# A change to a kernel

A Trainium2 kernel in Tile for eight cores. Each change is traced through the code before it is run; then its result is given, and at the end why.

## The inputs

From the reference program:

~~~python
kernel_name = 'mk_seq_postln_d2_jaxref_r8_36e66a'
~~~

The reference program's inputs, by name, type and shape, before any split over the cores:

~~~text
L0_attn_x: bfloat16 [4, 512, 512]
L0_attn_Wqkv: bfloat16 [512, 384]
L0_attn_bqkv: bfloat16 [384]
L0_attn_Wo: bfloat16 [128, 512]
L0_attn_bo: bfloat16 [512]
L0_ffn_gate_w: bfloat16 [2048, 512]
L0_ffn_gate_scale: bfloat16 [2048, 1]
L0_ffn_up_w: bfloat16 [2048, 512]
L0_ffn_up_scale: bfloat16 [2048, 1]
L0_ffn_down_w: bfloat16 [512, 2048]
L0_ffn_down_scale: bfloat16 [512, 1]
L1_attn_Wqkv: bfloat16 [512, 384]
L1_attn_bqkv: bfloat16 [384]
L1_attn_Wo: bfloat16 [128, 512]
L1_attn_bo: bfloat16 [512]
L1_ffn_w1: bfloat16 [1376, 512]
L1_ffn_w2: bfloat16 [1376, 512]
L1_ffn_w3: bfloat16 [512, 1376]
~~~

## The kernel

This version passes the check below.

~~~python
import math
import concourse.bass as bass
from concourse import mybir
from concourse.masks import make_identity
A = mybir.AluOpType
AF = mybir.ActivationFunctionType
AX = mybir.AxisListType
BF = mybir.dt.bfloat16
F32 = mybir.dt.float32
I16 = mybir.dt.int16
I32 = mybir.dt.int32
EIGHT = ("core_a", "core_b", "hbm")
NF4 = [-1.0, -0.6961928009986877, -0.5250730514526367, -0.39491748809814453, -0.28444138169288635,
       -0.18477343022823334, -0.09105003625154495, 0.0, 0.07958029955625534, 0.16093020141124725,
       0.24611230194568634, 0.33791524171829224, 0.44070982933044434, 0.5626170039176941,
       0.7229568362236023, 1.0]
BOUNDS = [(a + b) * 0.5 for a, b in zip(NF4[:-1], NF4[1:])]
NSCALE = 32766.0
def _bf(v):
    import numpy as np
    u = np.array([v], np.float32).view(np.uint32).astype(np.uint64)
    u = ((u + 0x7FFF + ((u >> 16) & 1)) >> 16) << 16
    return float(u.astype(np.uint32).view(np.float32)[0])
def _chain(codes):
    steps, acc = [], 0.0
    for c in codes:
        d = _bf(_bf(c) - acc)
        steps.append(d)
        acc = _bf(acc + d)
    return steps
def input_shard_spec():
    return {
        "L0_attn_x": (("core_a", "core_b"), None, None),
        "L0_ffn_gate_w": (EIGHT, None),
        "L0_ffn_gate_scale": (EIGHT, None),
        "L0_ffn_up_w": (EIGHT, None),
        "L0_ffn_up_scale": (EIGHT, None),
        "L0_ffn_down_w": (None, EIGHT),
        "L1_ffn_w1": (None, EIGHT),
        "L1_ffn_w2": (None, EIGHT),
        "L1_ffn_w3": (EIGHT, None),
    }
def kernel(tc, ins, outs):
    nc = tc.nc
    E = mybir.EngineType
    pid = nc.partition_id()
    with tc.sbuf_pool(name="cst", bufs=1) as cp, tc.sbuf_pool(name="wk", bufs=2) as wk, tc.sbuf_pool(name="hp", bufs=1) as hp, \
            tc.psum_pool(name="ps", bufs=2) as ps, \
            tc.manual_schedule(engines={E.PE, E.Activation, E.DVE, E.Pool, E.SP}):
        _body(tc, nc, pid, ins, outs, cp, wk, hp, ps)
def _body(tc, nc, pid, ins, outs, cp, wk, hp, ps):
    V, S, P, T = nc.vector, nc.scalar, nc.gpsimd, nc.tensor
    half2 = (pid % 2) * 2
    pair0 = (pid // 2) * 2
    out = outs[0][:, :, :].rearrange("b s d -> (b s) d")
    G = [list(range(8))]
    SC = 1.0 / math.sqrt(128.0)
    def ct(shape, dt, name):
        return cp.tile(shape, dt, name=name)
    def bank(tag, dt=F32):
        return ps.tile([128, 512] if dt == F32 else [128, 1024], dt, name=tag, tag=tag)
    xa = ct([128, 4, 512], BF, "xa")
    x_d = ins["L0_attn_x"][0, :, :].rearrange("(h p j) c -> p h (j c)", h=2, p=128, j=2)
    gw = ct([128, 2, 512], BF, "gw")
    uw = ct([128, 2, 512], BF, "uw")
    dw = ct([128, 4, 256], BF, "dw")
    wqkv = [ct([128, 4, 384], BF, f"wqkv{l}") for l in range(2)]
    wo = [ct([128, 512], BF, f"wo{l}") for l in range(2)]
    bqkv = [ct([128, 3], BF, f"bqkv{l}") for l in range(2)]
    bob = [ct([128, 512], BF, f"bob{l}") for l in range(2)]
    gsc = ct([128, 3, 4], BF, "gsc")
    nf = ct([128, 33, 64], BF, "nf")
    part = ct([128, 3], F32, "part")
    pall = ct([128, 8, 3], F32, "pall")
    guT = [ct([128, 2, 4, 128], BF, f"guT{j}") for j in range(2)]
    guA = [ct([128, 8, 2, 4, 128], BF, f"guA{j}") for j in range(2)]
    dT = ct([128, 2, 512], BF, "dT")
    dA = ct([128, 8, 2, 512], BF, "dA")
    w12T = ct([128, 1376], BF, "w12T")
    w12A = ct([128, 8, 1376], BF, "w12A")
    w3A = ct([128, 8, 11, 64], BF, "w3A")
    kv = ct([128, 512], BF, "kv")
    kvA = ct([128, 8, 512], BF, "kvA")
    yo = [ct([128, 512], BF, f"yo{i}") for i in range(2)]
    g0 = guA[0][:].rearrange("p r m c h -> p (r m c h)")
    yA = [g0[:, 4096 * i:4096 * (i + 1)].rearrange("p (r d) -> p r d", r=8) for i in range(2)]
    shared = [pall, guA[0], guA[1], dA, w12A, w3A, kvA]
    with tc.collective(replica_groups=G, shared_outs=[t[:] for t in shared], sems=9) as cc:
        P.memset(nf[:, 10:11, :], 0.0)
        P.memset(nf[:, 21:22, :], 0.0)
        P.memset(nf[:, 32:33, :], 0.0)
        P.memset(gsc[:, 0:2, 2:4], 0.0)
        w3T = ct([128, 11, 64], BF, "w3T")
        P.memset(w3T[96:128, 10, :], 0.0)
        mhalf = ct([128, 1], F32, "mhalf")
        P.memset(mhalf[:], -0.5)
        ident = ct([128, 128], BF, "ident")
        make_identity(nc, ident[:])
        ones = ct([128, 128], F32, "ones")
        P.memset(ones[:], 1.0)
        bqf = [ct([128, 3], F32, f"bqf{l}") for l in range(2)]
        sp = ct([128, 3, 4], F32, "sp")
        sn = ct([128, 3, 4], F32, "sn")
        def load_wqkv(l):
            nc.sync.dma_start(out=wqkv[l][:], in_=ins[f"L{l}_attn_Wqkv"][:, :].rearrange("(k p) f -> p k f", p=128))
        def load_wo(l):
            nc.sync.dma_start(out=wo[l][:], in_=ins[f"L{l}_attn_Wo"][:, :])
            nc.sync.dma_start(out=bob[l][:], in_=ins[f"L{l}_attn_bo"][:].unsqueeze(0).to_broadcast([128, 512]))
        def load_b(l, eng):
            with nc.allow_non_contiguous_dma(reason="small bias"):
                eng.dma_start(out=bqkv[l][:], in_=ins[f"L{l}_attn_bqkv"][:].rearrange("(k p) -> p k", p=128))
        nc.sync.dma_start(out=gw[:], in_=ins["L0_ffn_gate_w"][:, :].rearrange("(j p) d -> p j d", p=128))
        nc.sync.dma_start(out=uw[:], in_=ins["L0_ffn_up_w"][:, :].rearrange("(j p) d -> p j d", p=128))
        nc.sync.dma_start(out=dw[:], in_=ins["L0_ffn_down_w"][:, :].rearrange("(b p) h -> p b h", p=128))
        nc.sync.dma_start(out=xa[:].rearrange("p (h j) c -> p h (j c)", h=2), in_=x_d)
        load_wqkv(0)
        with nc.allow_non_contiguous_dma(reason="small scales"):
            S.dma_start(out=gsc[:, 0, 0:2], in_=ins["L0_ffn_gate_scale"][:, :].rearrange("(j p) o -> p (j o)", p=128))
            S.dma_start(out=gsc[:, 1, 0:2], in_=ins["L0_ffn_up_scale"][:, :].rearrange("(j p) o -> p (j o)", p=128))
            S.dma_start(out=gsc[:, 2, 0:4], in_=ins["L0_ffn_down_scale"][:, :].rearrange("(j p) o -> p (j o)", p=128))
        load_b(0, S)
        load_wo(0)
        for w, key in ((0, "L1_ffn_w1"), (1, "L1_ffn_w2")):
            src = ins[key][:, :]
            nc.sync.dma_start(out=nf[:, 11 * w:11 * w + 10, :], in_=src[0:1280, :].rearrange("(p t) d -> p t d", t=10))
            nc.sync.dma_start(out=nf[0:96, 11 * w + 10, :], in_=src[1280:1376, :])
        w3f = ins["L1_ffn_w3"][:, :].rearrange("(pr two) h -> pr (two h)", two=2)
        for g in range(4):
            n = min(704, 2752 - 704 * g)
            nc.sync.dma_start(out=nf[32 * g:32 * g + 32, 22:33, :].rearrange("p a b -> p (a b)")[:, 0:n],
                              in_=w3f[:, 704 * g:704 * g + n])
        load_b(1, nc.sync)
        load_wqkv(1)
        load_wo(1)
        def evac_bias(dst, src, bias, eng):
            if eng == "s":
                S.activation(out=dst, in_=src, func=AF.Identity, bias=bias)
            else:
                V.tensor_scalar(out=dst, in0=src, scalar1=bias, scalar2=None, op0=A.add)
        def copy(dst, src, eng):
            if eng == "s":
                S.activation(out=dst, in_=src, func=AF.Copy)
            else:
                V.tensor_copy(dst, src)
        sems = list(cc.sems)
        def bcast(dst, src, rep, sizes=None):
            s = sems.pop(0)
            inc = cc.remote_dma_broadcast_einops(dst, src, remote_sem=s, repeat=rep, sizes=sizes)
            cc.wait_inc(s, inc, acquire=[dst])
        def nf4(b0, finish):
            nb, N = 11, 704
            src = nf[:, b0:b0 + nb, :]
            am = wk.tile([128, 11], F32, name="am")
            V.tensor_reduce(out=am[:], in_=src, axis=AX.X, op=A.max, apply_absolute_value=True)
            rc = wk.tile([128, 11], F32, name="rc")
            V.tensor_scalar(out=rc[:], in0=am[:], scalar1=1e-30, scalar2=1.0 / NSCALE, op0=A.max, op1=A.mult)
            rv = wk.tile([128, 11], F32, name="rv")
            V.reciprocal(rv[:], rc[:])
            yield 950
            ni = wk.tile([128, 704], I16, name="ni")
            V.tensor_tensor(out=ni[:].rearrange("p (a b) -> p a b", b=64), in0=src,
                            in1=rv[:].unsqueeze(2).to_broadcast([128, nb, 64]), op=A.mult)
            yield 800
            neg = list(zip(range(6, -1, -1), _chain(NF4[6::-1])))
            pos = list(zip(range(7, 15), _chain(NF4[8:])))
            nacc = pacc = None
            for k in range(8):
                if k < 7:
                    i, d = neg[k]
                    t = wk.tile([128, 704], BF, name="nt", bufs=5)
                    V.tensor_scalar(out=t[:], in0=ni[:], scalar1=BOUNDS[i] * NSCALE, scalar2=d, op0=A.is_le, op1=A.mult)
                    if nacc is None:
                        nacc = t
                    else:
                        a2 = wk.tile([128, 704], BF, name="na")
                        P.tensor_tensor(out=a2[:], in0=nacc[:], in1=t[:], op=A.add)
                        nacc = a2
                    yield 255
                i, d = pos[k]
                t = wk.tile([128, 704], BF, name="pa") if pacc is None else wk.tile([128, 704], BF, name="pt", bufs=1)
                V.tensor_scalar(out=t[:], in0=ni[:], scalar1=BOUNDS[i] * NSCALE, scalar2=d, op0=A.is_gt, op1=A.mult)
                if pacc is None:
                    pacc = t
                else:
                    a2 = wk.tile([128, 704], BF, name="pa")
                    V.tensor_tensor(out=a2[:], in0=pacc[:], in1=t[:], op=A.add)
                    pacc = a2
                yield 690
            yield 0
            finish(pacc, nacc, am)
            yield 1300
        def join(dst, pacc, nacc, am):
            sm = wk.tile([128, 704], BF, name="nsum", bufs=1)
            V.tensor_tensor(out=sm[:], in0=pacc[:], in1=nacc[:], op=A.add)
            V.tensor_tensor(out=dst, in0=sm[:].rearrange("p (a b) -> p a b", b=64),
                            in1=am[:].unsqueeze(2).to_broadcast([128, 11, 64]), op=A.mult)
        w12q = ct([128, 11, 2, 64], BF, "w12q")
        w3q = ct([128, 11, 64], BF, "w3q")
        w3o = ct([64, 1376], BF, "w3o")
        def finish12():
            for t0 in (0, 8):
                n = min(8, 11 - t0)
                pt = bank("tp", BF)
                cols = 0
                for t in range(t0, t0 + n):
                    r = 128 if t < 10 else 96
                    T.transpose(pt[:, cols:cols + r], w12q[0:r, t, :, :].rearrange("p a b -> p (a b)"), ident[0:r, 0:r])
                    cols += r
                S.activation(out=w12T[:, t0 * 128:t0 * 128 + cols], in_=pt[:, 0:cols], func=AF.Copy)
            bcast(w12A[:], w12T[:], "R (i q) f -> S (R q) i f", {"i": 8, "q": 16})
        def scatter3():
            w3qf = w3q[:].rearrange("p a b -> p (a b)")
            for g, f0, n, odd, h0 in ((0, 0, 704, 0, 0), (1, 0, 672, 0, 704), (1, 672, 32, 1, 0), (2, 0, 704, 1, 32), (3, 0, 640, 1, 736)):
                nc.sync.dma_start(out=w3o[odd:64:2, h0:h0 + n], in_=w3qf[32 * g:32 * g + 32, f0:f0 + n])
        def finish3():
            pt = bank("tp", BF)
            w3p = w3o[:, 0:1280].rearrange("o (p t) -> o t p", t=10)
            for t in range(11):
                if t < 10:
                    T.transpose(pt[:, t * 64:(t + 1) * 64], w3p[:, t, :], ident[0:64, 0:64])
                else:
                    T.transpose(pt[0:96, t * 64:(t + 1) * 64], w3o[:, 1280:1376], ident[0:64, 0:64])
            S.activation(out=w3T[:, 0:10, :].rearrange("p a b -> p (a b)"), in_=pt[:, 0:640], func=AF.Copy)
            S.activation(out=w3T[0:96, 10, :], in_=pt[0:96, 640:704], func=AF.Copy)
            bcast(w3A[:].rearrange("p r t o -> p r (t o)"), w3T[:].rearrange("p t o -> p (t o)"), "R p f -> S p R f")
        def nf4_all():
            yield from nf4(0, lambda p, n, a: join(w12q[:, :, 0, :], p, n, a))
            yield from nf4(11, lambda p, n, a: join(w12q[:, :, 1, :], p, n, a))
            finish12()
            yield 10
            yield from nf4(22, lambda p, n, a: join(w3q[:], p, n, a))
            scatter3()
            yield 4000
            finish3()
            yield 10
        gen = nf4_all()
        def fill(budget):
            while budget > 0:
                c = next(gen, None)
                if c is None:
                    return
                budget -= c
        scr = hp.tile([128, 1024], BF, name="da")
        S.activation(out=scr[:], in_=gw[:].rearrange("p a b -> p (a b)"), func=AF.Abs, accum_out=part[:, 0:1])
        V.tensor_reduce(out=part[:, 1:2], in_=uw[:].rearrange("p a b -> p (a b)"), axis=AX.X, op=A.add,
                        apply_absolute_value=True)
        scr2 = hp.tile([128, 1024], BF, name="db")
        S.activation(out=scr2[:], in_=dw[:].rearrange("p a b -> p (a b)"), func=AF.Abs, accum_out=part[:, 2:3])
        bcast(pall[:].rearrange("p r k -> p r k"), part[:], "R p k -> S p R k")
        V.tensor_copy(sp[:], gsc[:])
        V.tensor_scalar(out=sn[:], in0=gsc[:], scalar1=-1.0, scalar2=None, op0=A.mult)
        V.tensor_copy(bqf[0][:], bqkv[0][:])
        xT = ct([128, 4, 512], BF, "xT")
        for cpair in range(2):
            pt = bank("tp", BF)
            for ci in range(2):
                c = cpair * 2 + ci
                for k in range(4):
                    T.transpose(pt[:, ci * 512 + k * 128: ci * 512 + (k + 1) * 128], xa[:, k, c * 128:(c + 1) * 128], ident[:])
            copy(xT[:, cpair * 2:cpair * 2 + 2, :].rearrange("p a b -> p (a b)"), pt[:], "vs"[cpair])
        red = ct([128, 3], F32, "red")
        V.tensor_reduce(out=red[:], in_=pall[:].rearrange("p r k -> p k r"), axis=AX.X, op=A.add)
        tp = bank("o")
        T.matmul(tp[:, 0:3], lhsT=ones[:], rhs=red[:], start=True, stop=True)
        thr = ct([128, 2, 3], F32, "thr")
        k7 = 0.7 / (2048.0 * 512.0)
        V.tensor_scalar(out=thr[:, 0, :], in0=tp[:, 0:3], scalar1=k7, scalar2=None, op0=A.mult)
        V.tensor_scalar(out=thr[:, 1, :], in0=tp[:, 0:3], scalar1=-k7, scalar2=None, op0=A.mult)
        def ternary(dst_p, dst_n, src, m, col):
            V.tensor_scalar(out=dst_p, in0=src, scalar1=thr[:, 0, m:m + 1], scalar2=sp[:, m, col:col + 1], op0=A.is_gt, op1=A.mult)
            V.tensor_scalar(out=dst_n, in0=src, scalar1=thr[:, 1, m:m + 1], scalar2=sn[:, m, col:col + 1], op0=A.is_lt, op1=A.mult)
        def gu_piece(j):
            for m, w in ((0, gw), (1, uw)):
                a = wk.tile([128, 512], BF, name="ta")
                b = wk.tile([128, 512], BF, name="tb")
                ternary(a[:], b[:], w[:, j, :], m, j)
                pt = bank("tp")
                for c in range(4):
                    T.matmul(pt[:, c * 128:(c + 1) * 128], lhsT=a[:, c * 128:(c + 1) * 128], rhs=ident[:], start=True, stop=False)
                    T.matmul(pt[:, c * 128:(c + 1) * 128], lhsT=b[:, c * 128:(c + 1) * 128], rhs=ident[:], start=False, stop=True)
                S.activation(out=guT[j][:, m, :, :].rearrange("p a b -> p (a b)"), in_=pt[:], func=AF.Copy)
            bcast(guA[j][:].rearrange("p r m c h -> p r (m c h)"), guT[j][:].rearrange("p m c h -> p (m c h)"),
                  "R p f -> S p R f")
        def d_piece():
            da = hp.tile([128, 4, 256], BF, name="da")
            db = hp.tile([128, 4, 256], BF, name="db")
            for b4 in range(4):
                ternary(da[:, b4, :], db[:, b4, :], dw[:, b4, :], 2, b4)
            for j in range(2):
                pt = bank("tp")
                for b4 in range(4):
                    T.matmul(pt[:, b4 * 128:(b4 + 1) * 128], lhsT=da[:, b4, j * 128:(j + 1) * 128], rhs=ident[:], start=True, stop=False)
                    T.matmul(pt[:, b4 * 128:(b4 + 1) * 128], lhsT=db[:, b4, j * 128:(j + 1) * 128], rhs=ident[:], start=False, stop=True)
                S.activation(out=dT[:, j, :], in_=pt[:], func=AF.Copy)
            bcast(dA[:].rearrange("p r j o -> p r (j o)"), dT[:].rearrange("p j o -> p (j o)"), "R p f -> S p R f")
        def bias_row(l):
            bp = bank("o")
            T.matmul(bp[:], lhsT=bqkv[l][:, 2:3].to_broadcast([128, 128]), rhs=wo[l][:], start=True, stop=True)
            b = ct([128, 512], F32, f"bo{l}")
            V.tensor_tensor(out=b[:], in0=bp[:], in1=bob[l][:], op=A.add)
            return b
        def scores(l, i, keys):
            sc = bank("o")
            T.matmul(sc[:], lhsT=QT[l][:, i * 128:(i + 1) * 128], rhs=keys, start=True, stop=True)
            nm = wk.tile([128, 1], F32, name=f"nm{i}")
            mx = wk.tile([128, 1], F32, name=f"mx{i}")
            V.tensor_reduce(out=mx[:], in_=sc[:], axis=AX.X, op=A.max)
            V.tensor_scalar(out=nm[:], in0=mx[:], scalar1=-SC, scalar2=None, op0=A.mult)
            pr = hp.tile([128, 512], BF, name=f"pr{i}")
            sm = wk.tile([128, 1], F32, name=f"sm{i}")
            S.activation(out=pr[:], in_=sc[:], func=AF.Exp, bias=nm[:], scale=SC, accum_out=sm[:])
            return pr, sm
        def probsT(pr, i, eng):
            pt = bank("tp", BF)
            for k in range(4):
                T.transpose(pt[:, k * 128:(k + 1) * 128], pr[:, k * 128:(k + 1) * 128], ident[:])
            pT = hp.tile([128, 4, 128], BF, name=f"pT{i}")
            copy(pT[:].rearrange("p a b -> p (a b)"), pt[:, 0:512], eng)
            return pT
        def pv_wo(l, i, pT, vals, eng):
            op = bank("u")
            for k in range(4):
                T.matmul(op[:, 0:128], lhsT=vals(k), rhs=pT[:, k, :], start=k == 0, stop=k == 3)
            oT = wk.tile([128, 128], BF, name=f"oT{i}")
            copy(oT[:], op[:, 0:128], eng)
            wp = bank("g")
            T.matmul(wp[:], lhsT=oT[:], rhs=wo[l][:], start=True, stop=True)
            return wp
        def residual(wp, sm, xb, i):
            ri = wk.tile([128, 1], F32, name=f"ri{i}")
            V.reciprocal(ri[:], sm[:])
            y = hp.tile([128, 512], F32, name=f"y{i}")
            V.scalar_tensor_tensor(out=y[:], in0=wp[:], scalar=ri[:], in1=xb[:, i, :], op0=A.mult, op1=A.add)
            return y
        def layernorm(y, dst, i, view=lambda a: a):
            st = wk.tile([128, 6], F32, name=f"st{i}")
            V.bn_stats(out=st[:], in_=y[:])
            mv = wk.tile([128, 2], F32, name=f"mv{i}")
            V.bn_aggr(out=mv[:], in_=st[:])
            ve = wk.tile([128, 1], F32, name=f"ve{i}")
            V.tensor_scalar(out=ve[:], in0=mv[:, 1:2], scalar1=1e-5, scalar2=None, op0=A.add)
            rs = wk.tile([128, 1], F32, name=f"rs{i}")
            P.tensor_tensor(out=rs[:], in0=ve[:], in1=mhalf[:], op=A.pow)
            V.tensor_scalar(out=dst, in0=view(y[:]), scalar1=mv[:, 0:1], scalar2=rs[:], op0=A.subtract, op1=A.mult)
        def transposed(src, dst, i, eng):
            pt = bank("tp", BF)
            for c in range(4):
                T.transpose(pt[:, c * 128:(c + 1) * 128], src[:, c * 128:(c + 1) * 128], ident[:])
            copy(dst[:, :, i * 128:(i + 1) * 128], pt[:, 0:512].rearrange("p (a b) -> p a b", a=4), eng)
        def gate_up(tiles, gl, ul, xTt, hid, n0=0, nt=256, budget=0):
            gp, up = bank("g"), bank("u")
            rows = tiles[0][1]
            for dstp, wl in ((gp, gl), (up, ul)):
                for n, (t, _) in enumerate(tiles):
                    for c in range(4):
                        T.matmul(dstp[0:rows, n * nt:(n + 1) * nt], lhsT=wl(t, c, rows), rhs=xTt[:, c, n0:n0 + nt],
                                 start=c == 0, stop=c == 3)
            N = len(tiles) * nt
            sg = wk.tile([128, 512], BF, name="sg")
            S.activation(out=sg[0:rows, 0:N], in_=gp[0:rows, 0:N], func=AF.Silu)
            t = tiles[0][0]
            V.tensor_tensor(out=hid[0:rows, t:t + len(tiles), n0:n0 + nt], in0=up[0:rows, 0:N].rearrange("p (a b) -> p a b", b=nt),
                            in1=sg[0:rows, 0:N].rearrange("p (a b) -> p a b", b=nt), op=A.mult)
            fill(budget)
        KT = ct([128, 512], BF, "KT0")
        QT = [ct([128, 256], BF, f"QT{l}") for l in range(2)]
        V0 = ct([128, 4, 128], BF, "V0")
        kp = bank("g")
        for c in range(4):
            T.matmul(kp[:], lhsT=wqkv[0][:, c, 128:256], rhs=xT[:, c, :], start=c == 0, stop=c == 3)
        evac_bias(KT[:], kp[:], bqf[0][:, 1:2], "s")
        qp = bank("u")
        for c in range(4):
            T.matmul(qp[:], lhsT=wqkv[0][:, c, 0:128], rhs=xT[:, c, :], start=c == 0, stop=c == 3)
        gu_piece(0)
        V.tensor_scalar(out=QT[0][:].rearrange("p (a b) -> p a b", a=2), in0=qp[:].rearrange("p (a b) -> p a b", a=4)[:, bass.ds(half2, 2), :],
                        scalar1=bqf[0][:, 0:1], scalar2=None, op0=A.add)
        gu_piece(1)
        vp = bank("g")
        for k in range(4):
            for c in range(4):
                T.matmul(vp[:, k * 128:(k + 1) * 128], lhsT=xT[:, c, k * 128:(k + 1) * 128],
                         rhs=wqkv[0][:, c, 256:384], start=c == 0, stop=c == 3)
        S.activation(out=V0[:].rearrange("p a b -> p (a b)"), in_=vp[:], func=AF.Copy)
        bo0 = bias_row(0)
        pr0, sm0 = scores(0, 0, KT[:])
        pr1, sm1 = scores(0, 1, KT[:])
        xb = hp.tile([128, 2, 512], F32, name="xb", tag="xb")
        P.tensor_tensor(out=xb[:], in0=xa[:, bass.ds(half2, 2), :], in1=bo0[:].unsqueeze(1).to_broadcast([128, 2, 512]), op=A.add)
        pT0 = probsT(pr0, 0, "v")
        pT1 = probsT(pr1, 1, "s")
        wp0 = pv_wo(0, 0, pT0, lambda k: V0[:, k, :], "v")
        wp1 = pv_wo(0, 1, pT1, lambda k: V0[:, k, :], "s")
        x1 = ct([128, 2, 512], BF, "x1")
        x1T = hp.tile([128, 4, 256], BF, name="x1T", tag="xTt")
        y0 = residual(wp0, sm0, xb, 0)
        layernorm(y0, x1[:, 0, :], 0)
        transposed(x1[:, 0, :], x1T, 0, "s")
        hid = hp.tile([128, 16, 256], BF, name="hid", tag="hid")
        def gu0(j, i):
            for t in (8 * j, 8 * j + 4):
                gate_up([(t + k, 128) for k in range(4)], lambda t, c, r: guA[t // 8][:, t % 8, 0, c, :],
                        lambda t, c, r: guA[t // 8][:, t % 8, 1, c, :], x1T, hid, n0=i * 128, nt=128, budget=1450)
        gu0(0, 0)
        y1 = residual(wp1, sm1, xb, 1)
        layernorm(y1, x1[:, 1, :], 1)
        transposed(x1[:, 1, :], x1T, 1, "s")
        d_piece()
        gu0(0, 1)
        gu0(1, 0)
        gu0(1, 1)
        V.tensor_copy(bqf[1][:], bqkv[1][:])
        x2 = ct([128, 2, 512], BF, "x2")
        x2T = hp.tile([128, 4, 256], BF, name="x2T", tag="xTt")
        kvb = {}
        def down0(i):
            dp = bank("o")
            for t in range(16):
                T.matmul(dp[:], lhsT=hid[:, t, i * 128:(i + 1) * 128], rhs=dA[:, t % 8, t // 8, :], start=t == 0, stop=t == 15)
            return dp
        def ln2(dp, i):
            y = hp.tile([128, 512], F32, name=f"y{i}")
            V.tensor_tensor(out=y[:], in0=dp[:], in1=x1[:, i, :], op=A.add)
            layernorm(y, x2[:, i, :], i)
        def kv_proj(i):
            s = slice(i * 128, (i + 1) * 128)
            kp = bank("g")
            for c in range(4):
                T.matmul(kp[:, 0:128], lhsT=wqkv[1][:, c, 128:256], rhs=x2T[:, c, s], start=c == 0, stop=c == 3)
            evac_bias(kv[:, s], kp[:, 0:128], bqf[1][:, 1:2], "s")
            vp = bank("u")
            for c in range(4):
                T.matmul(vp[:, 0:128], lhsT=x2T[:, c, s], rhs=wqkv[1][:, c, 256:384], start=c == 0, stop=c == 3)
            copy(kv[:, 256 + i * 128:384 + i * 128], vp[:, 0:128], "v")
        def q_proj(i):
            s = slice(i * 128, (i + 1) * 128)
            qp = bank("g")
            for c in range(4):
                T.matmul(qp[:, 0:128], lhsT=wqkv[1][:, c, 0:128], rhs=x2T[:, c, s], start=c == 0, stop=c == 3)
            evac_bias(QT[1][:, s], qp[:, 0:128], bqf[1][:, 0:1], "s")
        fill(1500)
        dp0 = down0(0)
        bo1 = bias_row(1)
        dp1 = down0(1)
        fill(1500)
        ln2(dp0, 0)
        fill(1500)
        transposed(x2[:, 0, :], x2T, 0, "s")
        kv_proj(0)
        q_proj(0)
        xb1 = hp.tile([128, 2, 512], F32, name="xb1", tag="xb")
        P.tensor_tensor(out=xb1[:, 0, :], in0=x2[:, 0, :], in1=bo1[:], op=A.add)
        ln2(dp1, 1)
        transposed(x2[:, 1, :], x2T, 1, "s")
        kv_proj(1)
        bcast(kvA[:], kv[:], "R p f -> S p R f")
        q_proj(1)
        P.tensor_tensor(out=xb1[:, 1, :], in0=x2[:, 1, :], in1=bo1[:], op=A.add)
        fill(2500)
        kvp = ct([128, 2, 512], BF, "kvp")
        V.tensor_copy(kvp[:], kvA[:, bass.ds(pair0, 2), :])
        keys = kvp[:, :, 0:256]
        vals = lambda k: kvp[:, k // 2, 256 + (k % 2) * 128:384 + (k % 2) * 128]
        pr0, sm0 = scores(1, 0, keys)
        pr1, sm1 = scores(1, 1, keys)
        pT0 = probsT(pr0, 0, "v")
        pT1 = probsT(pr1, 1, "s")
        wp0 = pv_wo(1, 0, pT0, vals, "v")
        wp1 = pv_wo(1, 1, pT1, vals, "s")
        x3 = ct([128, 2, 4, 8, 16], BF, "x3")
        x3T = hp.tile([128, 4, 256], BF, name="x3T", tag="xTt")
        p3 = lambda a: a.rearrange("p (R j q) -> p R j q", R=8, j=4)
        hid1 = hp.tile([128, 11, 256], BF, name="hid1", tag="hid")
        y0 = residual(wp0, sm0, xb1, 0)
        layernorm(y0, x3[:, 0].rearrange("p j R q -> p R j q"), 0, p3)
        transposed(x3[:, 0].rearrange("p j R q -> p (j R q)"), x3T, 0, "s")
        y1 = residual(wp1, sm1, xb1, 1)
        layernorm(y1, x3[:, 1].rearrange("p j R q -> p R j q"), 1, p3)
        def gu1(i):
            for tl in ([(t, 128) for t in range(0, 4)], [(t, 128) for t in range(4, 8)], [(8, 128), (9, 128)], [(10, 96)]):
                gate_up(tl, lambda t, c, r: w12A[:, c, t * 128:t * 128 + r], lambda t, c, r: w12A[:, 4 + c, t * 128:t * 128 + r],
                        x3T, hid1, n0=i * 128, nt=128, budget=600 if i == 0 else 0)
        outv = out.rearrange("(r p j) d -> p r j d", r=8, p=128, j=2)
        def down1(i):
            dp = bank("o")
            for t in range(11):
                r = 128 if t < 10 else 96
                T.matmul(dp[:], lhsT=hid1[0:r, t, i * 128:(i + 1) * 128], rhs=w3A[0:r, :, t, :], start=t == 0, stop=t == 10)
            y = hp.tile([128, 512], F32, name=f"y{i}")
            V.tensor_tensor(out=p3(y[:]), in0=p3(dp[:]), in1=x3[:, i].rearrange("p j R q -> p R j q"), op=A.add)
            layernorm(y, yo[i][:], i)
            bcast(yA[i], yo[i][:], "R p f -> S p R f")
            nc.sync.dma_start(out=outv[:, :, i, :], in_=yA[i])
        gu1(0)
        transposed(x3[:, 1].rearrange("p j R q -> p (j R q)"), x3T, 1, "s")
        fill(100000)
        gu1(1)
        down1(0)
        down1(1)
~~~

## The check

Each version is built for the chip and then run in the instruction-level simulator with its race detector on. The run must end, and the outputs must be finite and agree with the reference within bounds. A version can fail by a data race, a semaphore race, a deadlock, NaN or inf, wrong values, a read of memory that it has not written, or a refusal by the build. The simulator fills memory that was never written with NaN and refuses most reads of bytes that still belong to an earlier tile. Tile gives a tile its slot at its first write; tiles of one tag take their slots in the order in which the code first writes them, while other ready work may be reordered; a deadlock over slots is found when the kernel is built.

## Change 1, to the kernel above

~~~diff
--- before.py
+++ after.py
@@ -50,7 +50,7 @@
         _body(tc, nc, pid, ins, outs, cp, wk, hp, ps)
 def _body(tc, nc, pid, ins, outs, cp, wk, hp, ps):
     V, S, P, T = nc.vector, nc.scalar, nc.gpsimd, nc.tensor
-    half2 = (pid % 2) * 2
+    half = nc.sync.snap(nc.sync.partition_id() % 2) if hasattr(nc.sync, "snap") else nc.sync.partition_id() % 2
     pair0 = (pid // 2) * 2
     out = outs[0][:, :, :].rearrange("b s d -> (b s) d")
     G = [list(range(8))]
@@ -61,6 +61,7 @@
         return ps.tile([128, 512] if dt == F32 else [128, 1024], dt, name=tag, tag=tag)
     xa = ct([128, 4, 512], BF, "xa")
     x_d = ins["L0_attn_x"][0, :, :].rearrange("(h p j) c -> p h (j c)", h=2, p=128, j=2)
+    xv = xa[:].rearrange("p (h j) c -> p h (j c)", h=2)
     gw = ct([128, 2, 512], BF, "gw")
     uw = ct([128, 2, 512], BF, "uw")
     dw = ct([128, 4, 256], BF, "dw")
@@ -70,13 +71,14 @@
     bob = [ct([128, 512], BF, f"bob{l}") for l in range(2)]
     gsc = ct([128, 3, 4], BF, "gsc")
     nf = ct([128, 33, 64], BF, "nf")
-    part = ct([128, 3], F32, "part")
-    pall = ct([128, 8, 3], F32, "pall")
+    part = ct([128, 4], F32, "part")
+    pall = ct([128, 8, 4], F32, "pall")
+    zero = ct([128, 1], F32, "zero")
+    junk = ct([128, 1], BF, "junk")
     guT = [ct([128, 2, 4, 128], BF, f"guT{j}") for j in range(2)]
     guA = [ct([128, 8, 2, 4, 128], BF, f"guA{j}") for j in range(2)]
     dT = ct([128, 2, 512], BF, "dT")
     dA = ct([128, 8, 2, 512], BF, "dA")
-    w12T = ct([128, 1376], BF, "w12T")
     w12A = ct([128, 8, 1376], BF, "w12A")
     w3A = ct([128, 8, 11, 64], BF, "w3A")
     kv = ct([128, 512], BF, "kv")
@@ -85,7 +87,7 @@
     g0 = guA[0][:].rearrange("p r m c h -> p (r m c h)")
     yA = [g0[:, 4096 * i:4096 * (i + 1)].rearrange("p (r d) -> p r d", r=8) for i in range(2)]
     shared = [pall, guA[0], guA[1], dA, w12A, w3A, kvA]
-    with tc.collective(replica_groups=G, shared_outs=[t[:] for t in shared], sems=9) as cc:
+    with tc.collective(replica_groups=G, shared_outs=[t[:] for t in shared], sems=10) as cc:
         P.memset(nf[:, 10:11, :], 0.0)
         P.memset(nf[:, 21:22, :], 0.0)
         P.memset(nf[:, 32:33, :], 0.0)
@@ -98,6 +100,7 @@
         make_identity(nc, ident[:])
         ones = ct([128, 128], F32, "ones")
         P.memset(ones[:], 1.0)
+        V.memset(zero[:], 0.0)
         bqf = [ct([128, 3], F32, f"bqf{l}") for l in range(2)]
         sp = ct([128, 3, 4], F32, "sp")
         sn = ct([128, 3, 4], F32, "sn")
@@ -112,7 +115,8 @@
         nc.sync.dma_start(out=gw[:], in_=ins["L0_ffn_gate_w"][:, :].rearrange("(j p) d -> p j d", p=128))
         nc.sync.dma_start(out=uw[:], in_=ins["L0_ffn_up_w"][:, :].rearrange("(j p) d -> p j d", p=128))
         nc.sync.dma_start(out=dw[:], in_=ins["L0_ffn_down_w"][:, :].rearrange("(b p) h -> p b h", p=128))
-        nc.sync.dma_start(out=xa[:].rearrange("p (h j) c -> p h (j c)", h=2), in_=x_d)
+        nc.sync.dma_start(out=xv[:, 0:1, :], in_=x_d[:, bass.ds(half, 1), :])
+        nc.sync.dma_start(out=xv[:, 1:2, :], in_=x_d[:, bass.ds(1 - half, 1), :])
         load_wqkv(0)
         with nc.allow_non_contiguous_dma(reason="small scales"):
             S.dma_start(out=gsc[:, 0, 0:2], in_=ins["L0_ffn_gate_scale"][:, :].rearrange("(j p) o -> p (j o)", p=128))
@@ -147,20 +151,25 @@
             s = sems.pop(0)
             inc = cc.remote_dma_broadcast_einops(dst, src, remote_sem=s, repeat=rep, sizes=sizes)
             cc.wait_inc(s, inc, acquire=[dst])
-        def nf4(b0, finish):
-            nb, N = 11, 704
-            src = nf[:, b0:b0 + nb, :]
-            am = wk.tile([128, 11], F32, name="am")
-            V.tensor_reduce(out=am[:], in_=src, axis=AX.X, op=A.max, apply_absolute_value=True)
-            rc = wk.tile([128, 11], F32, name="rc")
-            V.tensor_scalar(out=rc[:], in0=am[:], scalar1=1e-30, scalar2=1.0 / NSCALE, op0=A.max, op1=A.mult)
-            rv = wk.tile([128, 11], F32, name="rv")
-            V.reciprocal(rv[:], rc[:])
-            yield 950
-            ni = wk.tile([128, 704], I16, name="ni")
-            V.tensor_tensor(out=ni[:].rearrange("p (a b) -> p a b", b=64), in0=src,
-                            in1=rv[:].unsqueeze(2).to_broadcast([128, nb, 64]), op=A.mult)
-            yield 800
+        am = ct([128, 33], F32, "am")
+        rv = ct([128, 33], F32, "rv")
+        actq = []
+        def fillA(n):
+            for _ in range(n):
+                if actq:
+                    actq.pop(0)()
+        def absmax():
+            V.tensor_reduce(out=am[:], in_=nf[:], axis=AX.X, op=A.max, apply_absolute_value=True)
+            V.tensor_scalar(out=rv[:], in0=am[:], scalar1=1e-30, scalar2=1.0 / NSCALE, op0=A.max, op1=A.mult)
+            V.reciprocal(rv[:], rv[:])
+        nis = {}
+        def scale_in(c):
+            nis[c] = wk.tile([128, 704], I16, name="ni")
+            def one(t):
+                S.activation(out=nis[c][:, t * 64:(t + 1) * 64], in_=nf[:, 11 * c + t, :], func=AF.Copy, scale=rv[:, 11 * c + t:11 * c + t + 1])
+            actq.extend([lambda t=t: one(t) for t in range(11)])
+        def nf4(c, dst, after):
+            ni = nis[c]
             neg = list(zip(range(6, -1, -1), _chain(NF4[6::-1])))
             pos = list(zip(range(7, 15), _chain(NF4[8:])))
             nacc = pacc = None
@@ -186,28 +195,26 @@
                     V.tensor_tensor(out=a2[:], in0=pacc[:], in1=t[:], op=A.add)
                     pacc = a2
                 yield 690
-            yield 0
-            finish(pacc, nacc, am)
-            yield 1300
-        def join(dst, pacc, nacc, am):
             sm = wk.tile([128, 704], BF, name="nsum", bufs=1)
-            V.tensor_tensor(out=sm[:], in0=pacc[:], in1=nacc[:], op=A.add)
-            V.tensor_tensor(out=dst, in0=sm[:].rearrange("p (a b) -> p a b", b=64),
-                            in1=am[:].unsqueeze(2).to_broadcast([128, 11, 64]), op=A.mult)
-        w12q = ct([128, 11, 2, 64], BF, "w12q")
-        w3q = ct([128, 11, 64], BF, "w3q")
+            P.tensor_tensor(out=sm[:], in0=pacc[:], in1=nacc[:], op=A.add)
+            def one(t):
+                S.activation(out=dst(t), in_=sm[:, t * 64:(t + 1) * 64], func=AF.Copy, scale=am[:, 11 * c + t:11 * c + t + 1])
+            actq.extend([lambda t=t: one(t) for t in range(11)])
+            actq.extend(after)
+        wq = [ct([128, 11, 64], BF, f"wq{c}") for c in range(3)]
+        w3q = wq[2]
         w3o = ct([64, 1376], BF, "w3o")
-        def finish12():
-            for t0 in (0, 8):
-                n = min(8, 11 - t0)
-                pt = bank("tp", BF)
-                cols = 0
-                for t in range(t0, t0 + n):
-                    r = 128 if t < 10 else 96
-                    T.transpose(pt[:, cols:cols + r], w12q[0:r, t, :, :].rearrange("p a b -> p (a b)"), ident[0:r, 0:r])
-                    cols += r
-                S.activation(out=w12T[:, t0 * 128:t0 * 128 + cols], in_=pt[:, 0:cols], func=AF.Copy)
-            bcast(w12A[:], w12T[:], "R (i q) f -> S (R q) i f", {"i": 8, "q": 16})
+        wT = [ct([64, 1376], BF, f"wT{c}") for c in range(2)]
+        def finish12(c, t0, n):
+            pt = bank("tp", BF)
+            cols = 0
+            for t in range(t0, t0 + n):
+                r = 128 if t < 10 else 96
+                T.transpose(pt[0:64, cols:cols + r], wq[c][0:r, t, :], ident[0:r, 0:r])
+                cols += r
+            S.activation(out=wT[c][:, t0 * 128:t0 * 128 + cols], in_=pt[0:64, 0:cols], func=AF.Copy)
+        def send12(c):
+            bcast(w12A[:, 4 * c:4 * c + 4, :], wT[c][:], "R (i q) f -> S (R q) i f", {"i": 4, "q": 16})
         def scatter3():
             w3qf = w3q[:].rearrange("p a b -> p (a b)")
             for g, f0, n, odd, h0 in ((0, 0, 704, 0, 0), (1, 0, 672, 0, 704), (1, 672, 32, 1, 0), (2, 0, 704, 1, 32), (3, 0, 640, 1, 736)):
@@ -224,15 +231,12 @@
             S.activation(out=w3T[0:96, 10, :], in_=pt[0:96, 640:704], func=AF.Copy)
             bcast(w3A[:].rearrange("p r t o -> p r (t o)"), w3T[:].rearrange("p t o -> p (t o)"), "R p f -> S p R f")
         def nf4_all():
-            yield from nf4(0, lambda p, n, a: join(w12q[:, :, 0, :], p, n, a))
-            yield from nf4(11, lambda p, n, a: join(w12q[:, :, 1, :], p, n, a))
-            finish12()
-            yield 10
-            yield from nf4(22, lambda p, n, a: join(w3q[:], p, n, a))
-            scatter3()
-            yield 4000
-            finish3()
-            yield 10
+            for c in range(2):
+                yield from nf4(c, lambda t, c=c: wq[c][:, t, :],
+                               [lambda: None, lambda c=c: finish12(c, 0, 8), lambda c=c: (finish12(c, 8, 3), send12(c))])
+                if c == 0:
+                    scale_in(2)
+            yield from nf4(2, lambda t: wq[2][:, t, :], [scatter3])
         gen = nf4_all()
         def fill(budget):
             while budget > 0:
@@ -240,13 +244,15 @@
                 if c is None:
                     return
                 budget -= c
+        def flat(t):
+            return t.rearrange("p a b -> p (a b)")
         scr = hp.tile([128, 1024], BF, name="da")
-        S.activation(out=scr[:], in_=gw[:].rearrange("p a b -> p (a b)"), func=AF.Abs, accum_out=part[:, 0:1])
-        V.tensor_reduce(out=part[:, 1:2], in_=uw[:].rearrange("p a b -> p (a b)"), axis=AX.X, op=A.add,
-                        apply_absolute_value=True)
+        S.activation(out=scr[:], in_=flat(gw[:]), func=AF.Abs, accum_out=part[:, 0:1])
+        V.tensor_reduce(out=part[:, 1:2], in_=flat(uw[:]), axis=AX.X, op=A.add, apply_absolute_value=True)
         scr2 = hp.tile([128, 1024], BF, name="db")
-        S.activation(out=scr2[:], in_=dw[:].rearrange("p a b -> p (a b)"), func=AF.Abs, accum_out=part[:, 2:3])
-        bcast(pall[:].rearrange("p r k -> p r k"), part[:], "R p k -> S p R k")
+        S.activation(out=scr2[:, 0:512], in_=flat(dw[:, 0:2, :]), func=AF.Abs, accum_out=part[:, 2:3])
+        V.tensor_reduce(out=part[:, 3:4], in_=flat(dw[:, 2:4, :]), axis=AX.X, op=A.add, apply_absolute_value=True)
+        bcast(pall[:], part[:], "R p k -> S p R k")
         V.tensor_copy(sp[:], gsc[:])
         V.tensor_scalar(out=sn[:], in0=gsc[:], scalar1=-1.0, scalar2=None, op0=A.mult)
         V.tensor_copy(bqf[0][:], bqkv[0][:])
@@ -257,11 +263,21 @@
                 c = cpair * 2 + ci
                 for k in range(4):
                     T.transpose(pt[:, ci * 512 + k * 128: ci * 512 + (k + 1) * 128], xa[:, k, c * 128:(c + 1) * 128], ident[:])
-            copy(xT[:, cpair * 2:cpair * 2 + 2, :].rearrange("p a b -> p (a b)"), pt[:], "vs"[cpair])
-        red = ct([128, 3], F32, "red")
+                copy(xT[:, c, :], pt[:, ci * 512:(ci + 1) * 512], "vs"[ci])
+        KT = ct([128, 512], BF, "KT0")
+        QT = [ct([128, 256], BF, f"QT{l}") for l in range(2)]
+        V0 = ct([128, 4, 128], BF, "V0")
+        qp = bank("u")
+        for c in range(4):
+            T.matmul(qp[:, 0:256], lhsT=wqkv[0][:, c, 0:128], rhs=xT[:, c, 0:256], start=c == 0, stop=c == 3)
+        kp = bank("g")
+        for c in range(4):
+            T.matmul(kp[:], lhsT=wqkv[0][:, c, 128:256], rhs=xT[:, c, :], start=c == 0, stop=c == 3)
+        red = ct([128, 4], F32, "red")
         V.tensor_reduce(out=red[:], in_=pall[:].rearrange("p r k -> p k r"), axis=AX.X, op=A.add)
+        V.tensor_tensor(out=red[:, 2:3], in0=red[:, 2:3], in1=red[:, 3:4], op=A.add)
         tp = bank("o")
-        T.matmul(tp[:, 0:3], lhsT=ones[:], rhs=red[:], start=True, stop=True)
+        T.matmul(tp[:, 0:3], lhsT=ones[:], rhs=red[:, 0:3], start=True, stop=True)
         thr = ct([128, 2, 3], F32, "thr")
         k7 = 0.7 / (2048.0 * 512.0)
         V.tensor_scalar(out=thr[:, 0, :], in0=tp[:, 0:3], scalar1=k7, scalar2=None, op0=A.mult)
@@ -269,23 +285,27 @@
         def ternary(dst_p, dst_n, src, m, col):
             V.tensor_scalar(out=dst_p, in0=src, scalar1=thr[:, 0, m:m + 1], scalar2=sp[:, m, col:col + 1], op0=A.is_gt, op1=A.mult)
             V.tensor_scalar(out=dst_n, in0=src, scalar1=thr[:, 1, m:m + 1], scalar2=sn[:, m, col:col + 1], op0=A.is_lt, op1=A.mult)
-        def gu_piece(j):
-            for m, w in ((0, gw), (1, uw)):
-                a = wk.tile([128, 512], BF, name="ta")
-                b = wk.tile([128, 512], BF, name="tb")
-                ternary(a[:], b[:], w[:, j, :], m, j)
-                pt = bank("tp")
-                for c in range(4):
-                    T.matmul(pt[:, c * 128:(c + 1) * 128], lhsT=a[:, c * 128:(c + 1) * 128], rhs=ident[:], start=True, stop=False)
-                    T.matmul(pt[:, c * 128:(c + 1) * 128], lhsT=b[:, c * 128:(c + 1) * 128], rhs=ident[:], start=False, stop=True)
-                S.activation(out=guT[j][:, m, :, :].rearrange("p a b -> p (a b)"), in_=pt[:], func=AF.Copy)
+        tern = {}
+        def gu_tern(j, m):
+            a = wk.tile([128, 512], BF, name="ta")
+            b = wk.tile([128, 512], BF, name="tb")
+            ternary(a[:], b[:], (gw, uw)[m][:, j, :], m, j)
+            tern[j, m] = a, b
+        def gu_trans(j, m):
+            a, b = tern[j, m]
+            pt = bank("tp")
+            for c in range(4):
+                T.matmul(pt[:, c * 128:(c + 1) * 128], lhsT=a[:, c * 128:(c + 1) * 128], rhs=ident[:], start=True, stop=False)
+                T.matmul(pt[:, c * 128:(c + 1) * 128], lhsT=b[:, c * 128:(c + 1) * 128], rhs=ident[:], start=False, stop=True)
+            S.activation(out=guT[j][:, m, :, :].rearrange("p a b -> p (a b)"), in_=pt[:], func=AF.Copy)
+        def gu_send(j):
             bcast(guA[j][:].rearrange("p r m c h -> p r (m c h)"), guT[j][:].rearrange("p m c h -> p (m c h)"),
                   "R p f -> S p R f")
-        def d_piece():
-            da = hp.tile([128, 4, 256], BF, name="da")
-            db = hp.tile([128, 4, 256], BF, name="db")
-            for b4 in range(4):
-                ternary(da[:, b4, :], db[:, b4, :], dw[:, b4, :], 2, b4)
+        da = hp.tile([128, 4, 256], BF, name="da")
+        db = hp.tile([128, 4, 256], BF, name="db")
+        def d_tern(b4):
+            ternary(da[:, b4, :], db[:, b4, :], dw[:, b4, :], 2, b4)
+        def d_trans():
             for j in range(2):
                 pt = bank("tp")
                 for b4 in range(4):
@@ -332,7 +352,7 @@
             y = hp.tile([128, 512], F32, name=f"y{i}")
             V.scalar_tensor_tensor(out=y[:], in0=wp[:], scalar=ri[:], in1=xb[:, i, :], op0=A.mult, op1=A.add)
             return y
-        def layernorm(y, dst, i, view=lambda a: a):
+        def layernorm(y, dst, i, view=lambda a: a, mid=0):
             st = wk.tile([128, 6], F32, name=f"st{i}")
             V.bn_stats(out=st[:], in_=y[:])
             mv = wk.tile([128, 2], F32, name=f"mv{i}")
@@ -341,13 +361,14 @@
             V.tensor_scalar(out=ve[:], in0=mv[:, 1:2], scalar1=1e-5, scalar2=None, op0=A.add)
             rs = wk.tile([128, 1], F32, name=f"rs{i}")
             P.tensor_tensor(out=rs[:], in0=ve[:], in1=mhalf[:], op=A.pow)
+            fill(mid)
             V.tensor_scalar(out=dst, in0=view(y[:]), scalar1=mv[:, 0:1], scalar2=rs[:], op0=A.subtract, op1=A.mult)
         def transposed(src, dst, i, eng):
             pt = bank("tp", BF)
             for c in range(4):
                 T.transpose(pt[:, c * 128:(c + 1) * 128], src[:, c * 128:(c + 1) * 128], ident[:])
             copy(dst[:, :, i * 128:(i + 1) * 128], pt[:, 0:512].rearrange("p (a b) -> p a b", a=4), eng)
-        def gate_up(tiles, gl, ul, xTt, hid, n0=0, nt=256, budget=0):
+        def gate_up(tiles, gl, ul, xTt, hid, n0=0, nt=256, budget=0, na=0):
             gp, up = bank("g"), bank("u")
             rows = tiles[0][1]
             for dstp, wl in ((gp, gl), (up, ul)):
@@ -362,20 +383,16 @@
             V.tensor_tensor(out=hid[0:rows, t:t + len(tiles), n0:n0 + nt], in0=up[0:rows, 0:N].rearrange("p (a b) -> p a b", b=nt),
                             in1=sg[0:rows, 0:N].rearrange("p (a b) -> p a b", b=nt), op=A.mult)
             fill(budget)
-        KT = ct([128, 512], BF, "KT0")
-        QT = [ct([128, 256], BF, f"QT{l}") for l in range(2)]
-        V0 = ct([128, 4, 128], BF, "V0")
-        kp = bank("g")
-        for c in range(4):
-            T.matmul(kp[:], lhsT=wqkv[0][:, c, 128:256], rhs=xT[:, c, :], start=c == 0, stop=c == 3)
+            fillA(na)
         evac_bias(KT[:], kp[:], bqf[0][:, 1:2], "s")
-        qp = bank("u")
-        for c in range(4):
-            T.matmul(qp[:], lhsT=wqkv[0][:, c, 0:128], rhs=xT[:, c, :], start=c == 0, stop=c == 3)
-        gu_piece(0)
-        V.tensor_scalar(out=QT[0][:].rearrange("p (a b) -> p a b", a=2), in0=qp[:].rearrange("p (a b) -> p a b", a=4)[:, bass.ds(half2, 2), :],
-                        scalar1=bqf[0][:, 0:1], scalar2=None, op0=A.add)
-        gu_piece(1)
+        for m in range(2):
+            gu_tern(0, m)
+        evac_bias(QT[0][:], qp[:, 0:256], bqf[0][:, 0:1], "v")
+        for m in range(2):
+            gu_trans(0, m)
+        gu_send(0)
+        pr0, sm0 = scores(0, 0, KT[:])
+        pr1, sm1 = scores(0, 1, KT[:])
         vp = bank("g")
         for k in range(4):
             for c in range(4):
@@ -383,29 +400,40 @@
                          rhs=wqkv[0][:, c, 256:384], start=c == 0, stop=c == 3)
         S.activation(out=V0[:].rearrange("p a b -> p (a b)"), in_=vp[:], func=AF.Copy)
         bo0 = bias_row(0)
-        pr0, sm0 = scores(0, 0, KT[:])
-        pr1, sm1 = scores(0, 1, KT[:])
         xb = hp.tile([128, 2, 512], F32, name="xb", tag="xb")
-        P.tensor_tensor(out=xb[:], in0=xa[:, bass.ds(half2, 2), :], in1=bo0[:].unsqueeze(1).to_broadcast([128, 2, 512]), op=A.add)
+        for i in range(2):
+            P.tensor_tensor(out=xb[:, i, :], in0=xa[:, i, :], in1=bo0[:], op=A.add)
+        gu_tern(1, 0)
         pT0 = probsT(pr0, 0, "v")
+        gu_tern(1, 1)
         pT1 = probsT(pr1, 1, "s")
         wp0 = pv_wo(0, 0, pT0, lambda k: V0[:, k, :], "v")
-        wp1 = pv_wo(0, 1, pT1, lambda k: V0[:, k, :], "s")
+        gu_trans(1, 0)
+        gu_trans(1, 1)
+        gu_send(1)
+        wp1 = pv_wo(0, 1, pT1, lambda k: V0[:, k, :], "v")
+        S.activation(out=junk[:], in_=zero[:], func=AF.Silu)
         x1 = ct([128, 2, 512], BF, "x1")
         x1T = hp.tile([128, 4, 256], BF, name="x1T", tag="xTt")
         y0 = residual(wp0, sm0, xb, 0)
         layernorm(y0, x1[:, 0, :], 0)
         transposed(x1[:, 0, :], x1T, 0, "s")
+        y1 = residual(wp1, sm1, xb, 1)
+        layernorm(y1, x1[:, 1, :], 1)
+        for b4 in range(4):
+            d_tern(b4)
         hid = hp.tile([128, 16, 256], BF, name="hid", tag="hid")
         def gu0(j, i):
             for t in (8 * j, 8 * j + 4):
                 gate_up([(t + k, 128) for k in range(4)], lambda t, c, r: guA[t // 8][:, t % 8, 0, c, :],
-                        lambda t, c, r: guA[t // 8][:, t % 8, 1, c, :], x1T, hid, n0=i * 128, nt=128, budget=1450)
+                        lambda t, c, r: guA[t // 8][:, t % 8, 1, c, :], x1T, hid, n0=i * 128, nt=128, budget=1450, na=5)
+        absmax()
+        scale_in(0)
+        scale_in(1)
+        fillA(11)
         gu0(0, 0)
-        y1 = residual(wp1, sm1, xb, 1)
-        layernorm(y1, x1[:, 1, :], 1)
         transposed(x1[:, 1, :], x1T, 1, "s")
-        d_piece()
+        d_trans()
         gu0(0, 1)
         gu0(1, 0)
         gu0(1, 1)
@@ -421,7 +449,7 @@
         def ln2(dp, i):
             y = hp.tile([128, 512], F32, name=f"y{i}")
             V.tensor_tensor(out=y[:], in0=dp[:], in1=x1[:, i, :], op=A.add)
-            layernorm(y, x2[:, i, :], i)
+            layernorm(y, x2[:, i, :], i, mid=500)
         def kv_proj(i):
             s = slice(i * 128, (i + 1) * 128)
             kp = bank("g")
@@ -438,18 +466,19 @@
             for c in range(4):
                 T.matmul(qp[:, 0:128], lhsT=wqkv[1][:, c, 0:128], rhs=x2T[:, c, s], start=c == 0, stop=c == 3)
             evac_bias(QT[1][:, s], qp[:, 0:128], bqf[1][:, 0:1], "s")
-        fill(1500)
         dp0 = down0(0)
         bo1 = bias_row(1)
+        S.activation(out=junk[:], in_=zero[:], func=AF.Exp)
+        fill(3500)
+        fillA(14)
         dp1 = down0(1)
-        fill(1500)
         ln2(dp0, 0)
-        fill(1500)
         transposed(x2[:, 0, :], x2T, 0, "s")
         kv_proj(0)
         q_proj(0)
         xb1 = hp.tile([128, 2, 512], F32, name="xb1", tag="xb")
         P.tensor_tensor(out=xb1[:, 0, :], in0=x2[:, 0, :], in1=bo1[:], op=A.add)
+        fill(1000)
         ln2(dp1, 1)
         transposed(x2[:, 1, :], x2T, 1, "s")
         kv_proj(1)
@@ -457,6 +486,7 @@
         q_proj(1)
         P.tensor_tensor(out=xb1[:, 1, :], in0=x2[:, 1, :], in1=bo1[:], op=A.add)
         fill(2500)
+        fillA(14)
         kvp = ct([128, 2, 512], BF, "kvp")
         V.tensor_copy(kvp[:], kvA[:, bass.ds(pair0, 2), :])
         keys = kvp[:, :, 0:256]
@@ -471,6 +501,7 @@
         x3T = hp.tile([128, 4, 256], BF, name="x3T", tag="xTt")
         p3 = lambda a: a.rearrange("p (R j q) -> p R j q", R=8, j=4)
         hid1 = hp.tile([128, 11, 256], BF, name="hid1", tag="hid")
+        S.activation(out=junk[:], in_=zero[:], func=AF.Silu)
         y0 = residual(wp0, sm0, xb1, 0)
         layernorm(y0, x3[:, 0].rearrange("p j R q -> p R j q"), 0, p3)
         transposed(x3[:, 0].rearrange("p j R q -> p (j R q)"), x3T, 0, "s")
@@ -479,7 +510,7 @@
         def gu1(i):
             for tl in ([(t, 128) for t in range(0, 4)], [(t, 128) for t in range(4, 8)], [(8, 128), (9, 128)], [(10, 96)]):
                 gate_up(tl, lambda t, c, r: w12A[:, c, t * 128:t * 128 + r], lambda t, c, r: w12A[:, 4 + c, t * 128:t * 128 + r],
-                        x3T, hid1, n0=i * 128, nt=128, budget=600 if i == 0 else 0)
+                        x3T, hid1, n0=i * 128, nt=128, budget=600 if i == 0 else 0, na=6)
         outv = out.rearrange("(r p j) d -> p r j d", r=8, p=128, j=2)
         def down1(i):
             dp = bank("o")
@@ -494,6 +525,8 @@
         gu1(0)
         transposed(x3[:, 1].rearrange("p j R q -> p (j R q)"), x3T, 1, "s")
         fill(100000)
+        fillA(100)
         gu1(1)
+        finish3()
         down1(0)
         down1(1)
~~~

### Trace

1. Hunks in order.
- `half` becomes an SP value; the two `xa` loads use `bass.ds(half, 1)` and `bass.ds(1 - half, 1)`.
- `part`, `pall` and `red` widen to 4 columns; `zero` and `junk` are new; `w12T` goes.
- `sems=9` becomes 10.
- `am` and `rv` become [128, 33] constants. `actq`/`fillA` form a deferred ScalarE list; `scale_in(c)` queues 11 writes of `ni` (tag "ni", bufs=2).
- `nf4` reads `nis[c]`, joins on Pool into `nsum` (bufs=1), and queues scaling, transposes and sends.
- `wq`, `wT` and `finish12`/`send12` work per matrix; `finish3` moves to after `gu1(1)`.
- The dw sum is split over two engines; Q and K projections move earlier; Q uses `xT[:, c, 0:256]`.
- `gu_piece` and `d_piece` are split into ternary, transpose and send parts.
- `fill`/`fillA` calls move: `na=5` in `gu0`, `fill(3500); fillA(14)` after `bias_row(1)`, `fill(2500); fillA(14)`, `na=6` in `gu1`, `fillA(100)`.

2. Own half first. `xv[:, 0:1, :]` takes x half `half` and slot 1 takes the other, so `xa[:, 0:2, :]` holds this core's rows. K comes from `xT` and V0 from the same `xT` columns, so keys and values are permuted together and softmax sums are unaffected. Q uses columns 0:256, and `xb` uses `xa[:, i, :]`. Indices are 0 or 1 of an axis of size 2. Consistent.

3. Semaphore count. Broadcasts: pall, guA[0], guA[1], dA, w12A twice, kvA, w3A, yA twice. That is 10 pops of `sems`, matching `sems=10`.

4. Threshold sums. Columns 2 and 3 of `part` each cover half of `dw`; `red[:, 2:3]` adds them, and the matmul reads `red[:, 0:3]`. `scr2[:, 0:512]` matches 2 x 256 elements. All four columns are written before `bcast(pall[:], part[:], ...)`. Closed.

5. w12 layout. Before, partition i*16+q ran over 128 with i in 0..7, w1 in the first 64. Now `wT[c]` has 64 = 4 x 16 partitions and lands at `w12A[:, 4 * c:4 * c + 4, :]`, the same place. `pt[0:64, cols:cols + r]` fits: 8 x 128 = 1024 columns, then 128 + 128 + 96 = 352.

6. PSUM tags tp, o, u, g with two slots each make eight banks. `kp` is evacuated by `evac_bias(KT[:], kp[:], ...)` before `vp`'s tile is used by later readers, and `qp` before the next "u" tiles. "ta"/"tb" hold two tiles each, and `gu_trans(0, m)` is written before `gu_tern(1, 0)`. `scr` and `scr2` finish their writes before `da` and `db` take those slots. No trouble.

7. Is `ni` written before `nf4` reads it? The writes exist only once `fillA` pops them, so the queue is counted. `scale_in(0)` and `scale_in(1)` queue 22; `fillA(11)` pops all of ni0. Left: 11, all ni1.

8. One `nf4` yields 255 and 690 for k = 0..6, then 690 for k = 7. `fill(1450)`: 1450-255-690 = 505, -255 = 250, -690 = -440, so two values of k per call. The fourth call covers k6 and k7: 255+690+690 = 1635. `gu0` runs four times with two `gate_up` each, eight calls named GU1..GU8.
- GU1: k0, k1 of nf4(0); five pops, 6 left.
- GU2: 1 left. GU3: 0. GU4: 0, nf4(0) paused after its last yield.
ni0 and ni1 are therefore complete before nf4(1) starts. That part closes.

9. GU5: `fill` resumes nf4(0), which writes `sm` and queues 11 scalings plus 3 `after` entries, 14. Then `if c == 0: scale_in(2)` queues 11, making 25. nf4(1) runs k0, k1. `fillA(5)` leaves 20.
- GU6: 15 left. GU7: 10 left. GU8: 5 left, nf4(1) paused after k7.
Twenty pops took the 14 entries of matrix 0 (`send12(0)` included) and six entries of ni2: t = 0..5. The five left are ni2, t = 6..10.

10. Does anything pop those five before ni2 is read? Between `gu0(1, 1)` and the next queue action stand `V.tensor_copy(bqf[1][:], bqkv[1][:])`, `down0(0)`, `bias_row(1)` and the Exp on `junk`; none calls `fillA`. Then comes `fill(3500)`, before `fillA(14)`.

11. `fill(3500)` resumes nf4(1): `sm`, then 14 more entries behind the five, 19 in the queue. It then enters `nf4(2, ...)`: `ni = nis[2]`, and at k = 0 `V.tensor_scalar(out=t[:], in0=ni[:], ...)` reads all 704 columns. Only columns 0:384 (6 x 64) have been written by instructions written so far. Columns 384:704 are written by the following `fillA(14)`, after the reads in the code.
The 3500 budget spends 945 x 3 = 2835, then 255 and 690, so k0..k3 of nf4(2) all read those columns first.

12. Could dependency tracking still order it right? Tile orders by the code's trace, so the later ScalarE writes come as write-after-read and wait for the VectorE reads. The earlier reads wait only for t = 0..5. No schedule supplies columns 384:704 in time.

13. What lies in those bytes? "ni" has two slots; ni0 and ni1 took them, and ni2 reuses a released one, its first write being t = 0 at GU7. Columns 384:704 of that slot still belong to an earlier `ni` tile. The simulator refuses such a read.

14. Remaining places. `nsum` has one slot: matrix 2's `sm` write comes inside `fill(2500)` with some matrix 1 scalings still queued, popped by the next `fillA(14)`. Pool would wait for ScalarE work that needs nothing from that `sm`, so no cycle shows there. `send12(1)` is popped in that same `fillA(14)`, before `gu1(0)` reads `w12A`. `scatter3` is popped by `fillA(100)` at the latest, before `finish3()`. `S.activation(..., func=AF.Copy, scale=rv[...])` uses a per-partition pointer scale, which the Trainium skill's ScalarE page allows. Whether the builder takes `1 - half` as a DMA index is not shown by the printed lines.

15. Weighing: the read of `ni[:]` in nf4(2) at k = 0 precedes five of the eleven writes of that tile in the code itself, on every schedule and every core. It is met before any output is formed. Forecast: the run is refused at that read, for bytes still belonging to an earlier tile.

Verdict before the run: it reads memory that it has not written, or goes out of bounds (chance of passing: 4 in 100).

### Result

The version read memory that it had not written, or went out of bounds.

~~~text
concourse.bass_interp.WorkerFailure: Worker process crashed during simulation: 1 (exit code 1), 3 (exit code 1), 6 (exit code 1), 7 (exit code 1)
Worker 1 raised RuntimeError: Attempt to read data for sbuf tensor ni_739 (id: 136) accessed memory that's potentially conflicting with
- ni_444 (line 167, id: 100)
(The other workers' errors are in this exception's `raised`, and on stderr.)
~~~

## Trying a fix

Steps 9 to 13 found this fault. The message's `ni_739` (id 136) is matrix 2's tile and `ni_444` (id 100) likely matrix 0's. Five pops must precede `fill(3500)`; draining there also empties the queue before matrix 1's entries join it.

~~~diff
--- before.py
+++ after.py
@@ -470,4 +470,5 @@
         bo1 = bias_row(1)
         S.activation(out=junk[:], in_=zero[:], func=AF.Exp)
+        fillA(5)
         fill(3500)
         fillA(14)
~~~

All eleven writes of matrix 2's `ni` now precede its reads. `fillA(14)` then pops all 14 entries of matrix 1, so no scaling still needs the single `nsum` slot when `fill(2500)` writes matrix 2's sum; the last `fillA(14)` takes its 12 entries. No tile or semaphore is added. The risk left is a later fault that the refused read hid, such as in the sends of `w12A` or the late `finish3()`. Chance of passing: 88 in 100.

The patched version passed the check.

The run confirms that the five pops close the early read and that the emptied queue brings no new fault in the simulator; the patched version was not run on a chip. It cures the fault. VectorE's first comparisons on matrix 2 now wait for those ScalarE writes; nothing of the change is given up. The literal 5 is enough only while at most five entries are left in the queue there, which depends on the budgets and pop counts before it, and the completeness of matrix 1's `ni` rests on the same kind of count.

## Why change 1 failed

Tile takes its dependencies from the order in which the code writes the instructions, so a write later in the code cannot feed an earlier read. The check refuses most reads of bytes that still belong to an earlier tile, and the message reports exactly such a read for two `ni` tiles. Before the change, one `V.tensor_tensor` inside `nf4` filled all of `ni` ahead of its comparisons.

A chip would be harmed: by the code, the first comparisons for `w3` would use stale codes in five of eleven blocks (not run).

The trace in hindsight. The forecast before the first run was right; steps 9 to 11 decided it and hold. Step 14's doubt over `1 - half` as a DMA index is settled: the build accepted it, since the run reached simulation. Its remark on `nsum` also holds: in the failing version two matrix 1 scalings are still queued when matrix 2's `sm` is written in `fill(2500)`, and the build found no cycle. How that would run was not shown, since the run stopped earlier; the patched version empties the queue first.

To carry over. When a tile's writes are moved into a queue drained by budgeted calls, count the entries popped before the first read in code order, tile by tile, because a write emitted after the read cannot supply it.
